# A change to a kernel

A Trainium2 kernel in raw Bass. Each change is traced through the code before it is run; then its result is given, and at the end why.

## The inputs

From the reference program:

~~~python
kernel_name = 'mk_lm_tower_d2_tok_ids256_r4_881ea7'
~~~

The reference program's inputs, by name, type and shape:

~~~text
x: int32 [16, 128]
L0_tok_emb: float32 [64, 128]
L0_tok_W_upd: float32 [128, 128]
L0_tok_b_upd: float32 [128]
L0_tok_W_f: float32 [128, 128]
L0_tok_b_f: float32 [128]
L0_tok_decay_param: float32 [1]
L0_tok_norm_g: float32 [128]
L0_tok_norm_b: float32 [128]
L0_tok_cms_ln_g: float32 [4, 128]
L0_tok_cms_ln_b: float32 [4, 128]
L0_tok_cms_W1: float32 [4, 128, 512]
L0_tok_cms_b1: float32 [4, 512]
L0_tok_cms_W2: float32 [4, 512, 128]
L0_tok_cms_b2: float32 [4, 128]
L0_tok_head_W: float32 [128, 64]
L0_tok_head_b: float32 [64]
L0_attn_slow_W: float32 [1296, 64]
L0_attn_out_W: float32 [64, 256]
L0_attn_ln_g: float32 [64]
L0_attn_ln_b: float32 [64]
L0_ffn_Wr: float32 [64, 8]
L0_ffn_br: float32 [8]
L0_ffn_W1: float32 [8, 64, 128]
L0_ffn_b1: float32 [8, 128]
L0_ffn_W2: float32 [8, 128, 64]
L0_ffn_b2: float32 [8, 64]
L0_ffn_gamma: float32 [64]
L0_ffn_beta: float32 [64]
L1_attn_Wqk: float32 [128, 64]
L1_attn_Wv: float32 [64, 64]
L1_attn_Wpos: float32 [8, 3]
L1_attn_bpos: float32 [8]
L1_attn_Wproj: float32 [64, 64]
L1_attn_bproj: float32 [64]
L1_attn_gating: float32 [8]
L1_ffn_gamma: float32 [64]
L1_ffn_beta: float32 [64]
L1_ffn_Wr: float32 [64, 8]
L1_ffn_br: float32 [8]
L1_ffn_W1: float32 [8, 64, 128]
L1_ffn_b1: float32 [8, 128]
L1_ffn_W2: float32 [8, 128, 64]
L1_ffn_b2: float32 [8, 64]
~~~

## The kernel

This version passes the check below. Parts that the changes do not touch are left out, as marked.

~~~python
from contextlib import ExitStack
import concourse.bass as bass
from concourse import mybir
ALU = mybir.AluOpType
ACT = mybir.ActivationFunctionType
F32 = mybir.dt.float32
I32 = mybir.dt.int32
AX_X = mybir.AxisListType.X
EPS = 1e-5
P = 128
T = 16
DT = 128
NL = 4
VOC = 64
D = 64
NH, DH = 8, 32
HB = NH * DH
E, FF = 8, 128
HD = D // NH
CH = 4
NC = T // CH
NU = NL * NC
N = T * P
GB = 8
NG = P // GB
# ... lines 26 to 28 left out
NS = 4
NW = 7
ROWS = [("norm_g", DT), ("norm_b", DT), ("b2", NL * DT), ("b_upd", DT), ("b_f", DT), ("head_b", VOC), ("decay", 1),
# ... lines 32 to 43 left out
        self.eng, self.sem, self.n = eng, sem, 0
# ... lines 45 to 47 left out
    def settle(self):
        self.eng.wait_ge(self.sem, self.n)
# ... lines 50 to 64 left out
def helds_of(t):
    return [(i, r0, r1) for i, (x, r0, r1) in enumerate(HELDS) if x == t]
def unit(w):
    return divmod(w, NC)
def build(nc, a):
    ROW, NROW = offsets(ROWS)
    COL, NCOL = offsets(COLS)
    with ExitStack() as ctx:
# ... lines 73 to 76 left out
        bank = [ctx.enter_context(nc.psum_tensor(f"bank{i}", [P, 512], F32)) for i in range(8)]
        rows = sb("rows", [P, NROW])
        cols = sb("cols", [P, NCOL])
        ident = sb("ident", [P, P])
        ones = sb("ones", [P, P])
# ... lines 82 to 84 left out
        WA = sb("weights", [P, 2 * NL * 4 * DT])
# ... lines 86 to 88 left out
        w1f = WA[:, 0:NL * 4 * DT]
        w2f = WA[:, NL * 4 * DT:2 * NL * 4 * DT]
# ... lines 91 to 95 left out
        SX = sb("sx", [P, 5 * HB + 2 * NH + 1024 + T * D])
        sloww = SX[:, 0:5 * HB + 2 * NH]
        xa = SX[:, 1296:2320].rearrange("p (k n) -> p k n", k=2)
        outw = sb("outw", [P, 2, D])
        wr = [sb(f"wr_{k}", [P, E]) for k in range(2)]
        def row(name, n=None, parts=P):
            lo, hi = ROW[name]
            return rows[0:parts, lo:hi]
        def col(name, k=0, parts=P):
            lo = COL[name][0]
# ... lines 106 to 108 left out
        XS = sb("xs", [P, T * DT + 1024 + 192])
        X = XS[:, 0:T * DT].rearrange("p (t d) -> p t d", t=T)
        stats = sb("stats", [P, 4, CH, 6])
        mv = sb("mv", [P, 4, CH, 2])
        rstd = sb("rstd", [P, 4, CH])
        xT = XS[:, T * DT:T * DT + 1024].rearrange("p (k n) -> p k n", k=2)
        G = sb("G", [P, 8, 512])
        decay = sb("decay", [P, 4])
# ... lines 117 to 144 left out
        smallv = sb("smallv", [P, 8, 32])
# ... lines 146 to 149 left out
        tok = KKf[:, 0:N].bitcast(I32)
# ... lines 151 to 155 left out
        emb, utab, embf = (RKf[0:VOC, DT * k:DT * k + DT] for k in range(3))
        embT = RKf[:, 3 * DT:3 * DT + VOC]
        wupd, wf = (RKf[:, DT * k:DT * k + DT] for k in (4, 5))
        UVf = UV[:].rearrange("p t n h -> p (t n h)")
        xn_tok = UVf[:, 4096:5120].rearrange("p (k t d) -> p k t d", k=2, t=CH)
# ... lines 161 to 169 left out
        sexp = KKf[:, 0:2048].rearrange("p (k h n) -> p k h n", k=2, h=NH)
# ... lines 171 to 173 left out
        pick = ident[:].rearrange("p (h k) -> p h k", k=32)[:, :, 0:HD + 1]
# ... lines 175 to 179 left out
        smax = RKf[:, 1408:1408 + 2 * NH].rearrange("p (k h) -> p k h", k=2)
# ... lines 181 to 189 left out
        m16 = sb("m16", [P, T])
        m4 = sb("m4", [P, NH // 2])
        lower = sb("lower", [P, E, E])
# ... lines 193 to 213 stand in the diff
        block = ctx.enter_context(nc.Block())
        LN = [("norm", 0), ("norm", 1), ("tok", 0), ("norm", 2), ("tok", 1), ("norm", 3), ("tok", 2), ("tok", 3)]
        LN += [("tok", w) for w in range(NC, NU)]
# ... lines 217 to 220 left out
        LNI = {k: i for i, k in enumerate(LN)}
# ... lines 222 to 241 left out
        def rstd_pool(pool, ch, key, n):
# ... lines 243 to 247 left out
            pool.tensor_tensor(rstd[:, k, 0:n], rstd[:, k, 0:n], neghalf[:, 0:n], ALU.pow).then_inc(s["ln_rstd"], 1)
        def rstd_twice(pool, ch, key, n):
# ... lines 250 to 252 left out
            ch(pool.tensor_scalar(rstd[:, k, 0:n], mv[:, k, 0:n, 1], 1.0 + EPS, EPS * EPS, ALU.mult, ALU.add))
            ch.settle()
            pool.tensor_tensor(rstd[:, k, 0:n], rstd[:, k, 0:n], neghalf[:, 0:n], ALU.pow).then_inc(s["ln_rstd"], 1)
        def norm_stats(dve, ch, key, tiles):
            i = LNI[key]
# ... lines 258 to 261 left out
            for j in range(len(tiles)):
                last = dve.bn_aggr(mv[:, k, j, :], stats[:, k, j, :])
# ... lines 264 to 266 left out
        def norm_apply(dve, key, tiles, outs):
            i = LNI[key]
            k = i % 4
            dve.wait_ge(s["ln_var"], i + 1)
            dve.wait_ge(s["ln_rstd"], i + 1)
            for j, (x, o) in enumerate(zip(tiles, outs)):
                last = dve.tensor_scalar(o, x, mv[:, k, j, 0:1], rstd[:, k, j:j + 1], ALU.subtract, ALU.mult)
            return last
        def relay(eng, g, j):
# ... lines 276 to 295 stand in the diff
            for t, n in ((w1, "w1"), (w2, "w2"), (headw[:], "headw")):
                sp.dma_start(t, a[n]).then_inc(s["load_mlp"], 16)
            sp.dma_start(sloww[0:D], a["sloww"]).then_inc(s["load_attn"], 16)
            sp.dma_start(outw[:], a["outw"]).then_inc(s["load_attn"], 16)
            for k in range(2):
                sp.dma_start(wr[k][0:D], a[f"wr_{k}"]).then_inc(s["load_experts"], 16)
# ... lines 302 to 308 stand in the diff
            for k in range(2):
                for t, n in ((ew1[k][0:D], "ew1"), (ew2[k][:], "ew2"), (eb2[k][:], "eb2")):
                    sp.dma_start(t, a[f"{n}_{k}"]).then_inc(s["load_experts"], 16)
            for t, n in ((wq[:, 0:D], "wq"), (wq[:, D:P], "wq"), (wk[:, 0:D], "wk"), (wk[:, D:P], "wk"),
                         (wv[0:D], "wv"), (wproj[0:D], "wproj")):
                sp.dma_start(t, a[n]).then_inc(s["load_experts"], 16)
            for c in range(NC - 1):
                sp.wait_ge(s["sum_done"], 2 * c + 2)
                sp.dma_start(a["out"][:, CH * c:CH * c + CH, :], H[:, CH * c:CH * c + CH, :]).then_inc(s["stored"], 16)
            sp.wait_ge(s["sum_done"], T // 2 - 1)
            sp.dma_start(a["out"][:, T - CH:T - 2, :], H[:, T - CH:T - 2, :]).then_inc(s["stored"], 16)
            sp.wait_ge(s["out_done"], 1)
            sp.dma_start(a["out"][:, T - 2:, :], H[:, T - 2:, :]).then_inc(s["stored"], 16)
            sp.wait_ge(s["stored"], 16 * (NC + 1))
        @block.gpsimd
        def _(pool):
            ch = Chain(pool, s["pool_chain"])
            ch(pool.memset(ident[:], 0.0))
            ch(pool.memset(ones[:], 1.0))
# ... lines 328 to 345 left out
            pool.wait_ge(s["load_rows"], 48)
# ... lines 347 to 355 left out
            def prepare(w):
# ... lines 357 to 361 left out
                pool.tensor_tensor(xb_tok[:, c], X[:, CH * c:CH * c + CH, :],
                                   b2[:, i, :].unsqueeze(1).broadcast_to([P, CH, DT]), ALU.add).then_inc(s["xb_ready"], 1)
            def row_scale(t):
# ... lines 365 to 368 left out
                pool.tensor_tensor(uv, uv, bsum[:, t].rearrange("p k h -> p (k h)").unsqueeze(2)
                                   .broadcast_to([P, 2 * NH, DH]), ALU.mult).then_inc(s["row_ready"], 1)
            def held(t):
                row_scale(t)
                ch.settle()
                for i, r0, r1_ in helds_of(t):
                    R = r1_ - r0
                    if i >= 4:
                        pool.wait_ge(s["held_mm"], i - 3)
                    pool.wait_ge(s["upd_done"], r1_)
                    out = PH[:, i % 4, 0:2 * HB * R].rearrange("p (r g j) -> p r g j", r=R, j=DH)
                    u = UV[:, r0:r1_].rearrange("p r n (h j) -> p r (n h) j", j=DH)
                    co = C[:, t, 0:2 * NH, r0:r1_].rearrange("p c r -> p r c").unsqueeze(3)\
                        .broadcast_to([P, R, 2 * NH, DH])
                    pool.tensor_tensor(out, u, co, ALU.mult).then_inc(s["held_p"], 1)
            def queries(t):
                part = queries_of(t)
                if part:
                    cq = C[:, t, 2 * NH:KD * NH, 0:t + 1]
                    pool.wait_ge(s["query_row"], t + 1)
                    ch(pool.tensor_tensor(cq, cq, rsum[:, t, 2, :].unsqueeze(2).broadcast_to([P, NH, t + 1]), ALU.mult))
                    ch.settle()
                for i, r0, r1_ in part:
# ... lines 392 to 394 left out
                    pool.wait_ge(s["upd_done"], r1_)
                    out = PQ[:, i % 4, 0:HB * R].rearrange("p (r h j) -> p r h j", r=R, h=NH)
                    u = UV[:, r0:r1_, 0].rearrange("p r (h j) -> p r h j", h=NH)
                    co = C[:, t, 2 * NH:KD * NH, r0:r1_].rearrange("p c r -> p r c").unsqueeze(3)\
                        .broadcast_to([P, R, NH, DH])
                    pool.tensor_tensor(out, u, co, ALU.mult).then_inc(s["query_p"], 1)
            rstd_pool(pool, ch, ("norm", 0), CH)
            affine(0)
            for c in range(NC):
# ... lines 404 to 409 stand in the diff
            pool.wait_ge(s["x_mm"], NC)
            for k in range(6):
                last = pool.memset(feat[k][:, :, T, :], 1.0)
# ... lines 413 to 418 left out
                ch(pool.memset(w[D:P], 0.0))
            pool.memset(sloww[D:P], 0.0).then_inc(s["pad"], 1)
            pool.wait_ge(s["pad"], 1)
            ch.settle()
            for w in range(NC, NU):
                prepare(w)
                rstd_pool(pool, ch, ("tok", w), CH)
            for c in range(NC):
                rstd_twice(pool, ch, ("a", c), CH)
            for c in range(NC):
                k = LNI[("a", c)] % 4
                r = slice(CH * c, CH * c + CH)
                full = [P, CH, D]
                once = smallv[:, c, 0:CH]
                ch(pool.tensor_scalar(once, mv[:, k, :, 1], EPS, None, ALU.add))
                ch.settle()
                ch(pool.tensor_tensor(once, once, neghalf[:, 0:CH], ALU.pow))
                ch(pool.tensor_tensor(XN[:, r, :], H[:, r, :], mv[:, k, :, 0].unsqueeze(2).broadcast_to(full), ALU.subtract))
                ch.settle()
                ch(pool.tensor_tensor(XN[:, r, :], XN[:, r, :], once.unsqueeze(2).broadcast_to(full), ALU.mult))
                ch.settle()
                pool.wait_ge(s["a_norm"], c + 1)
                pool.tensor_tensor(H[:, r, :], H[:, r, :], XN[:, r, :], ALU.add).then_inc(s["a_hx"], 1)
            pool.wait_ge(s["a_hx"], NC)
# ... lines 443 to 449 stand in the diff
            pool.wait_ge(s["sums_done"], 1)
            row_scale(0)
            for t in range(1, T):
                if t == CH:
# ... lines 454 to 466 stand in the diff
            for c in range(NC):
                rstd_pool(pool, ch, ("f0", c), CH)
            pool.wait_ge(s["x_norm"], NC)
            for k in range(2):
                pool.tensor_tensor(b2x[:, k], eb2[k][:].unsqueeze(1).broadcast_to([P, T, D]),
                                   m16[:].unsqueeze(2).broadcast_to([P, T, D]), ALU.mult).then_inc(s["b2x_ready"], 1)
# ... lines 473 to 476 left out
            pool.tensor_tensor(rel2, rel, rel, ALU.mult).then_inc(s["p_rel"], 1)
            def weighted(r):
                for t in r:
                    if t >= NW:
                        pool.wait_ge(s["x_down"], t - NW + 1)
                    pool.tensor_tensor(w2w[:, t % NW], ew2[0][:], wts[:, t].unsqueeze(2).broadcast_to([P, E, D]),
                                       ALU.mult).then_inc(s["w2w_ready"], 1)
            def second_norm(c):
                rstd_pool(pool, ch, ("d", c), CH)
                r = slice(CH * c, CH * c + CH)
                pool.wait_ge(s["d_norm"], c + 1)
                pool.tensor_tensor(H[:, r, :], H[:, r, :], row("bproj").unsqueeze(1).broadcast_to([P, CH, D]),
# ... lines 489 to 491 left out
            for c in range(NC):
# ... lines 493 to 497 left out
                ch(pool.tensor_tensor(yb, yb, row("gamma0").unsqueeze(1).broadcast_to([P, CH, D]), ALU.mult))
                ch.settle()
                ch(pool.tensor_tensor(yb, yb, row("beta0").unsqueeze(1).broadcast_to([P, CH, D]), ALU.add))
# ... lines 501 to 513 left out
                    ch.settle()
                h = H[:, 2 * p:2 * p + 2, :]
                pool.tensor_tensor(h, h, y[:, :, 0], ALU.add).then_inc(s["sum_done"], 1)
# ... lines 517 to 523 stand in the diff
                act.wait_ge(s["tok_T"], w + 1)
                if w >= 2:
                    act.wait_ge(s["tok_up"], 4 * (w - 1))
                act.activation(xT[:, w % 2, :], bank[0][:], ACT.Identity, bias=col("ln_b", i),
                               scale=col("ln_g", i)).then_inc(s["tok_hT"], 1)
            def gelus(w):
                i, c = unit(w)
                for f in range(4):
# ... lines 532 to 534 left out
                    act.activation(G[:, 4 * (w % 2) + f, :], up_bank(f)[:], ACT.Gelu,
                                   bias=col("b1", 4 * i + f)).then_inc(s["tok_gelu"], 1)
            def head(c):
# ... lines 538 to 542 left out
                act.activation(xT[:, c % 2, :], bank[0][:], ACT.Copy).then_inc(s["head_xT"], 1)
            def normalised(c):
                act.wait_ge(s["a_T"], c + 1)
                act.activation(oG[0:D, 512 * c:512 * c + 512].rearrange("p (g t b) -> p t g b", g=NG, t=CH),
                               bank[0][0:D, :].rearrange("p (t b g) -> p t g b", t=CH, g=NG), ACT.Identity,
                               bias=col("aln_b", parts=D), scale=col("aln_g", parts=D)).then_inc(s["a_oG"], 1)
                act.activation(oT[0:D, 512 * c:512 * c + 512], bank[0][0:D, :], ACT.Identity, bias=col("aln_b", parts=D),
                               scale=col("aln_g", parts=D)).then_inc(s["a_oT"], 1)
# ... lines 551 to 557 left out
            def save_values(t):
                act.wait_ge(s["uv_mm"], t + 1)
                act.activation(UV[:, t].rearrange("p n h -> p (n h)"), uv_bank(t)[:], ACT.Copy).then_inc(s["uv_saved"], 1)
            def read_keys(t):
                act.wait_ge(s["rk_sub"], t + 1)
                act.activation(RK[:, t, :], kdd[:, t % 2, :], ACT.Exp).then_inc(s["rk_exp"], 1)
            def turned_keys(c, n):
                act.wait_ge(s["rk_T"], 2 * c + n + 1)
                act.activation(feat[4 + n][:, :, CH * c:CH * c + CH, :].rearrange("p g t b -> p t g b"),
                               bank[7][:].rearrange("p (t b g) -> p t g b", t=CH, g=NG), ACT.Copy)                    .then_inc(s["rk_turned"], 1)
            def grams(g):
                for k in range(2):
                    for j in range(2):
                        h = 4 * k + j
                        act.wait_ge(s["gram_mm"], NH * g + h + 1)
                        if g >= NS:
                            relayed(act, g % NS, g // NS)
                        if g == NS - 1:
                            act.wait_ge(s["a_hx"], NC)
                        act.activation(stage[g % NS][:, :, h::NH, :].rearrange("p b k s -> p k b s"),
                                       bank[h][:, 0:KD * GB * SL].rearrange("p (k s b) -> p k b s", k=KD, s=SL),
                                       ACT.Copy).then_inc(s["gram_act"], 1)
            def held_out(t):
                act.wait_ge(s["held_mm"], helds_of(t)[-1][0] + 1)
                if t >= 2:
                    act.wait_ge(s["held_T"], t - 1)
                act.activation(accT[:], held_sum[:], ACT.Copy).then_inc(s["held_saved"], 1)
            def state(t):
                act.wait_ge(s["read_mm"], reads_of("rec", t)[-1][0] + 1)
                if t >= 2:
                    act.wait_ge(s["o_mm"], t - 1)
                act.activation(hsT[:, t % 2, :], h_bank(t)[:, 0:HB], ACT.Copy).then_inc(s["hs_saved"], 1)
            def exponentials(t):
# ... lines 591 to 598 stand in the diff
                if w + 1 < NU:
                    evict_T(w + 1)
            for c in range(1, NC):
# ... lines 602 to 622 left out
            bt = beta[:].rearrange("p t n h -> p (t n h)")
            act.activation(bt, bt, ACT.Exp, scale=-1.0).then_inc(s["beta_exp"], 1)
            for n in range(2):
# ... lines 626 to 631 stand in the diff
                    exponentials(t)
                if t and t + 1 < T:
                    held_out(t + 1)
                state(t)
            def experts(k, c):
# ... lines 637 to 641 left out
                if k == 0:
                    act.activation(dst, src, ACT.Copy).then_inc(s["x_xT"], 1)
                else:
                    act.activation(dst, src, ACT.Identity, bias=col("beta1", parts=D),
                                   scale=col("gamma1", parts=D)).then_inc(s["x_xT"], 1)
            def expert_gelus(k, c, e0=0, e1_=E):
                x = NC * k + c
                for e in range(e0, e1_):
# ... lines 650 to 652 left out
                    act.activation(G2[x % 2][:, e, :], bank[2 + e % 2][:], ACT.Gelu,
                                   bias=col(f"eb1{k}", e)).then_inc(s["x_gelu"], 1)
            act.wait_ge(s["mean_mm"], 1)
            act.activation(meanT[:], bank[7][0:D, 0:T], ACT.Copy, scale=1.0 / P).then_inc(s["mean_ready"], 1)
            experts(0, 0)
            for j in range(3):
                act.wait_ge(s["r_sub"], j + 1)
                act.activation(rsel[0:T, j, :], rsel[0:T, j, :], ACT.Exp).then_inc(s["r_exp"], 1)
# ... lines 661 to 663 left out
            act.activation(wtsT[:], bank[7][:, 256:384], ACT.Copy).then_inc(s["wT_ready"], 1)
            experts(0, 1)
            for c in range(NC):
# ... lines 667 to 670 left out
                if c == 1:
                    act.wait_ge(s["p_sub"], 1)
                    act.activation(plog, plog, ACT.Exp).then_inc(s["p_exp"], 1)
                    act.activation(gate[:, 0, :], row("gating"), ACT.Exp, scale=-1.0).then_inc(s["gate_exp"], 1)
# ... lines 675 to 678 left out
            def take_x(c):
                act.wait_ge(s["d_T"], c + 1)
                if c:
                    act.wait_ge(s["d_v"], c)
                act.activation(xa[0:D, 0, :], bank[0][0:D, :], ACT.Copy).then_inc(s["d_xT"], 1)
            def queries(c, h0, h1):
                act.wait_ge(s["d_q"], c + 1)
                for h in range(h0, h1):
                    act.activation(qd[c % 2][:, h, :], bank[1][:], ACT.Copy,
                                   scale=m4[:, h:h + 1]).then_inc(s["d_qd"], 1)
            def take_keys(c):
                act.wait_ge(s["d_k"], c + 1)
                act.activation(kz[c % 2], bank[0][:], ACT.Copy).then_inc(s["d_kcopy"], 1)
            def take_values(c):
                act.wait_ge(s["d_v"], c + 1)
                act.activation(vaug[c % 2][:, :, :, 0:HD], bank[1][:, 0:CH * D].rearrange("p (t h d) -> p t h d", t=CH, h=NH),
                               ACT.Copy).then_inc(s["d_vcopy"], 1)
            def take_attended(c):
                act.wait_ge(s["at_T"], c + 1)
                act.activation(xa[0:D, 1, :], bank[0][0:D, :], ACT.Copy).then_inc(s["at_xT"], 1)
            def take_positions(c):
                act.wait_ge(s["pos_mm"], c + 1)
                if c:
                    act.wait_ge(s["comb_done"], c)
                act.activation(att2.rearrange("p t (h d) -> p t h d", h=NH),
                               bank[1][:, 0:CH * D].rearrange("p (h t d) -> p t h d", h=NH, t=CH),
                               ACT.Copy).then_inc(s["pos_saved"], 1)
            def save_values_T(p):
                act.wait_ge(s["av_mm"], 2 * p + 2)
                if p >= 2:
                    act.wait_ge(s["av_back"], p - 1)
                act.activation(avT[:, p % 2, :], bank[6][:], ACT.Copy).then_inc(s["av_saved"], 1)
            def take_turned(t):
                for g in range(2):
                    act.wait_ge(s["s_T"], 2 * t + g + 1)
                    if t >= 2:
                        act.wait_ge(s["av_mm"], t - 1)
                    act.activation(pexp[:, t % 2, 4 * g:4 * g + 4, :].rearrange("p h n -> p (h n)"), bank[4 + g][:],
                                   ACT.Copy).then_inc(s["p_ready"], 1)
# ... lines 718 to 722 left out
            for t in range(T):
                c, j = divmod(t, CH)
                if t:
                    take_turned(t - 1)
# ... lines 727 to 737 stand in the diff
                    take_positions(c - 1)
                if j == 3 and c and t < T - 1:
                    take_attended(c - 1)
# ... lines 741 to 750 left out
            def save_weights(h):
                act.wait_ge(s["wT_mm"], 2 + h)
                r = slice(D * h, D * h + D)
                act.activation(wtsT[r, :], bank[6][r, 0:P], ACT.Copy).then_inc(s["wT_ready"], 1)
            def router_exp(h):
                act.wait_ge(s["rl_read"], 1 + h)
                r = rsel[:, 8 * h:8 * h + 8, :]
                act.activation(r, r, ACT.Exp).then_inc(s["rl_exp"], 1)
# ... lines 759 to 773 left out
            expert_gelus(1, 2)
            save_weights(1)
            expert_gelus(1, 3)
# ... lines 777 to 783 stand in the diff
                pe.wait_ge(s["onehot_ready"], c + 1)
                if c >= 2:
                    pe.wait_ge(s["mem_ready"], c - 1)
                mm(bank[4 + c % 2][:], utab[:], onehot[:, 512 * c:512 * c + 512],
                   start=True, stop=True).then_inc(s["u_mm"], 1)
            def embed(c):
                pe.wait_ge(s["mem_ready"], c + 1)
                if c == 0:
                    pe.wait_ge(s["tables_ready"], 2)
                    pe.wait_ge(s["load_emb"], 32)
# ... lines 794 to 797 left out
                for j in range(CH):
                    mm(o[j], onehot[:, t[j]], embf[:], start=(j == 0), stop=False, skip_group_check=True)
                for j in range(CH):
# ... lines 801 to 807 stand in the diff
                    last = nc.tensor.transpose(bank[0][:, P * j:P * j + P], xn_tok[:, w % 2, j, :], ident[:])
                last.then_inc(s["tok_T"], 1)
            def up(w):
# ... lines 811 to 1064 left out
            def bias(k):
# ... lines 1066 to 1070 left out
            pe.wait_ge(s["load_experts"], 16 * 14)
            pe.wait_ge(s["pad"], 2)
# ... lines 1073 to 1077 left out
            mm(bank[7][0:T, 96:96 + E], ones[0:T, 0:T], rout[0:T, 0, :], start=True, stop=True).then_inc(s["load_mm"], 1)
# ... lines 1079 to 1086 left out
            bias(0)
# ... lines 1088 to 1103 left out
            def scores(t):
                n = slice(P * (t % CH), P * (t % CH) + P)
                q_, k_ = qd[t // CH % 2], kz[t // CH % 2]
                if t % CH == 0:
                    pe.wait_ge(s["d_qd"], NH // 2 * (t // CH + 1))
# ... lines 1109 to 1115 stand in the diff
                low.then_inc(s["s_mm0"], 1)
                high.then_inc(s["s_mm1"], 1)
            def turn_scores(t):
                pe.wait_ge(s["s_exp"], t + 1)
                for g in range(2):
                    if t:
                        pe.wait_ge(s["p_ready"], 2 * (t - 1) + g + 1)
                    for j in range(4):
                        last = tr(bank[4 + g][:, P * j:P * j + P], sexp[:, t % 2, 4 * g + j, :], ident[:])
                    last.then_inc(s["s_T"], 1)
            def values(t):
                pe.wait_ge(s["p_ready"], 2 * t + 2)
                j = t % CH
                if j == 0:
                    pe.wait_ge(s["d_vcopy"], t // CH + 1)
                if t and t % 2 == 0:
                    pe.wait_ge(s["av_saved"], t // 2)
# ... lines 1133 to 1136 left out
                last.then_inc(s["av_mm"], 1)
            def values_back(p):
                pe.wait_ge(s["av_saved"], p + 1)
# ... lines 1140 to 1146 left out
                last.then_inc(s["av_back"], 1)
            def turn_input(c):
                pe.wait_ge(s["d_norm"], c + 1)
                if c:
                    pe.wait_ge(s["d_kcopy"], c)
# ... lines 1152 to 1155 left out
                last.then_inc(s["d_T"], 1)
            def project_qk(c):
                pe.wait_ge(s["d_xT"], c + 1)
# ... lines 1159 to 1276 left out
        def _(dve):
            ch = Chain(dve, s["dve_chain"])
            dve.wait_ge(s["consts"], 1)
            def one_hot(c):
# ... lines 1281 to 1283 left out
                dve.tensor_scalar(onehot[:, r], tok[0:VOC, r], iota_f[0:VOC, 0:1], None, ALU.is_equal)\
                    .then_inc(s["onehot_ready"], 1)
            def keeps(c):
                r = slice(512 * c, 512 * c + 512)
                ch(dve.tensor_scalar(keep[:, r], tok[:, r], 0.0, decay[:, 2:3], ALU.is_equal, ALU.max))
                ch.settle()
                ch(dve.memset(keep[:, r].rearrange("p (t q) -> p t q", t=CH)[:, :, 0], 0.0))
# ... lines 1291 to 1297 stand in the diff
            dve.wait_ge(s["decay_exp"], 1)
            ch(dve.tensor_scalar(decay[:, 1:2], decay[:, 0:1], 1.0, None, ALU.add))
            ch.settle()
            ch(dve.reciprocal(decay[:, 2:3], decay[:, 1:2]))
            ch.settle()
            keeps(0)
            dve.wait_ge(s["load_emb"], 32)
            dve.tensor_tensor(embf[:], emb[:], row("b_f", parts=VOC), ALU.add).then_inc(s["tables_ready"], 1)
            def memory(c):
                dve.wait_ge(s["u_mm"], c + 1)
                dve.tensor_tensor_scan(memT[:, 512 * c:512 * c + 512], keep[:, 512 * c:512 * c + 512],
                                       bank[4 + c % 2][:], 0.0, ALU.mult, ALU.add).then_inc(s["mem_ready"], 1)
            def first_tiles(c):
                return [embed_bank(c)[:, DT * j:DT * j + DT] for j in range(CH)]
            def first_stats(c):
                dve.wait_ge(s["x_mm"], c + 1)
                norm_stats(dve, ch, ("norm", c), first_tiles(c))
            def first_apply(c):
                norm_apply(dve, ("norm", c), first_tiles(c), [xtmp[:, CH * c + j, :] for j in range(CH)])\
                    .then_inc(s["norm_scaled"], 1)
            def unit_tiles(w):
                i, c = unit(w)
                return [X[:, CH * c + j, :] for j in range(CH)]
            def unit_stats(w):
                i, c = unit(w)
                if i == 0:
                    dve.wait_ge(s["norm_done"], c + 1)
                else:
                    dve.wait_ge(s["tok_add"], w - NC + 1)
                norm_stats(dve, ch, ("tok", w), unit_tiles(w))
            def unit_norm(w):
                if w >= 2:
                    dve.wait_ge(s["tok_T"], w - 1)
                norm_apply(dve, ("tok", w), unit_tiles(w), [xn_tok[:, w % 2, j, :] for j in range(CH)])\
                    .then_inc(s["tok_norm"], 1)
# ... lines 1333 to 1384 left out
            def sums(t0, t1):
                r = slice(t0, t1)
                ch(dve.reciprocal(rsum[:, r].rearrange("p t k h -> p t (k h)"), C[:, r, :, T]))
                ch.settle()
                ch(dve.tensor_tensor(bsum[:, r], beta[:, r], rsum[:, r, 0:2, :], ALU.mult))
                ch.settle()
                dve.tensor_tensor(bsum2[:, r], bsum[:, r], rsum[:, r, 0:2, :], ALU.mult).then_inc(s["sums_done"], 1)
# ... lines 1392 to 1401 left out
                    dve.tensor_tensor(uv, uv, held_back[:], ALU.subtract).then_inc(s["upd_done"], 1)
                else:
                    dve.tensor_copy(smallv[:, 6, 0:1], rsum[:, 0, 0, 0:1]).then_inc(s["upd_done"], 1)
# ... lines 1405 to 1421 left out
            def read_coefficients(t):
# ... lines 1423 to 1435 left out
                sums = ch.n
# ... lines 1437 to 1453 left out
            def next_query(t):
                update(t)
                dve.wait_ge(s["upd_done"], t + 1)
# ... lines 1457 to 1487 left out
            first_stats(0)
            one_hot(3)
            keeps(3)
# ... lines 1491 to 1504 stand in the diff
                    unit_stats(w + NC)
                    unit_norm(w + NC)
            add(NU - 3)
# ... lines 1508 to 1533 left out
            ch(dve.reciprocal(beta[:], beta[:]))
            for g in range(NG):
                grams(g)
            dve.wait_ge(s["gram_act"], 4 * NG)
# ... lines 1538 to 1545 stand in the diff
            sub, mul, plus = ALU.subtract, ALU.mult, ALU.add
            tt = dve.tensor_tensor
            for k in range(2):
                ch(dve.memset(vaug[k][:, :, :, HD:HD + 1], 1.0))
                ch(dve.memset(vaug[k][:, :, :, HD + 1:], 0.0))
            dve.wait_ge(s["masks"], 2)
            tt(m4[:], m16[:, 0:4], m16[:, 12:16], plus).then_inc(s["m4_ready"], 1)
            dve.wait_ge(s["pad"], 1)
# ... lines 1554 to 1556 left out
            def rank2(x, sel, n, parts):
                shape = [parts, n, E, E]
                own, other = x.unsqueeze(3).broadcast_to(shape), x.unsqueeze(2).broadcast_to(shape)
                a_, b_ = (c[0:parts, 0:n * E * E].rearrange("p (t e f) -> p t e f", t=n, e=E) for c in (cmp1, cmp2))
                ch(tt(a_, other, own, ALU.is_gt))
                ch(tt(b_, other, own, ALU.is_equal))
                ch.settle()
                ch(tt(b_, b_, lower[0:parts].unsqueeze(1).broadcast_to(shape), mul))
                ch.settle()
                ch(tt(a_, a_, b_, plus))
                ch.settle()
                ch(dve.tensor_reduce(sel, a_, AX_X, plus))
# ... lines 1569 to 1571 left out
            def small_softmax(x, j, out):
# ... lines 1573 to 1575 left out
                dve.tensor_scalar(rsel[0:T, j, :], x, m, None, sub).then_inc(s["r_sub"], 1)
# ... lines 1577 to 1660 left out
            tt(plog, plog, comb[:, 0, 0:NH].unsqueeze(2).broadcast_to([P, NH, P]), sub).then_inc(s["p_sub"], 1)
            chunk = [range(CH * c, CH * c + CH) for c in range(NC)]
            def add_experts(c):
                for t in chunk[c]:
                    dve.wait_ge(s["x_down"], t + 1)
                    tt(YB[0][:, t, :], bank[4 + t % 2][:, 0:D], YB[0][:, t, :], plus).then_inc(s["y_read"], 1)
# ... lines 1667 to 1674 left out
            def d_apply(c):
                norm_apply(dve, ("d", c), [H[:, t, :] for t in chunk[c]], [XN[:, t, :] for t in chunk[c]]).then_inc(s["d_norm"], 1)
# ... lines 1677 to 1689 left out
            keep_ = gate[:, 3, :].unsqueeze(1).broadcast_to(th)
            cb = [comb[:, k, :].rearrange("p (t h) -> p t h", t=CH) for k in range(6)]
            ch.settle()
            def normalise(t):
                for g in range(2):
# ... lines 1695 to 1712 stand in the diff
                if c:
                    dve.wait_ge(s["at_T"], c)
                o = bank[7][:, 0:CH * NH * 9].rearrange("p (t h d) -> p t h d", t=CH, h=NH)
                ch(dve.reciprocal(cb[0], o[:, :, :, HD]))
                ch.settle()
                ch(tt(cb[1], cb[0], keep_, mul))
                ch.settle()
                full = [P, CH, NH, HD]
                ch(tt(att.rearrange("p t (h d) -> p t h d", h=NH), o[:, :, :, 0:HD], cb[1].unsqueeze(3).broadcast_to(full), mul))
                ch.settle()
                tt(att, att, att2, plus).then_inc(s["comb_done"], 1)
            def add_attended(c):
# ... lines 1725 to 1727 left out
                tt(hc, bank[0][:, 0:CH * D].rearrange("p (t d) -> p t d", t=CH), hc, plus).then_inc(s["d_add"], 1)
# ... lines 1729 to 1809 left out
def kernel(**inp):
# ... lines 1811 to 1815 left out
    rows = {
# ... lines 1817 to 1862 left out
~~~

## The check

Each version is built for the chip and then run in the instruction-level simulator with its race detector on. The run must end, and the outputs must be finite and agree with the reference within bounds. A version can fail by a data race, a semaphore race, a deadlock, NaN or inf, wrong values, a read of memory that it has not written, or a refusal by the build. The simulator fills memory that was never written with NaN and refuses most reads of bytes that still belong to an earlier tile.

## Change 1, to the kernel above

~~~diff
--- before.py
+++ after.py
@@ -193,21 +193,21 @@
         gate = sb("gate", [P, 4, NH])
         comb = sb("comb", [P, 6, CH * NH])
         s = {n: sem(n) for n in """
-            load_tok_0 load_tok_1 load_tables load_rows load_emb onehot_ready load_mlp load_attn load_experts stored
+            load_tok_0 load_tok_1 unit_first unit_shift load_tables load_update load_rows load_emb onehot_ready load_mlp load_attn load_experts stored
             consts dve_chain act_chain pool_chain
             ln_var ln_rstd decay_exp utab_mm tables_ready u_mm mem_ready x_mm norm_scaled norm_done
             xb_ready tok_norm tok_T tok_hT tok_up tok_gelu tok_down tok_add
             head_T head_xT head_mm head_add
             a_norm a_hx a_T a_oT a_oG pad feat_ones feat_mm feat_exp feat_done uv_mm uv_saved rk_mm rk_sub rk_exp rk_T rk_turned
             beta_exp beta_done
-            gram_mm gram_act gram_dve coef_0 coef_1 coef_2 coef_3 copy_0 copy_1 copy_2 copy_3 sums_done row_ready held_p held_mm upd_done
+            gram_mm gram_act gram_dve coef_0 coef_1 coef_2 coef_3 copy_0 copy_1 copy_2 copy_3 copy_last sums_done row_ready held_p held_mm upd_done
             read_p read_mm h_exp e_sub hs_saved
             held_saved held_T h_T query_row query_p query_mm o_mm o_add
             masks b2x_ready x_norm mean_mm mean_ready logit_mm r_sub r_exp r_prob load_mm r_spread
             spread_mm w_ready wT_mm wT_ready bias_mm base_ready w2w_ready x_T x_xT x_up x_gelu x_down y_read
             f1_norm f_affine m4_ready
             p_rel p_sub p_exp p_done p_T p_evict gate_exp
-            d_norm d_T d_xT d_q d_qd d_k d_kcopy d_v d_vcopy s_mm0 s_mm1 s_sub s_fold s_exp s_T p_ready av_mm av_saved av_back pos_mm pos_saved
+            d_norm d_T d_xT d_q d_qd d_k d_kcopy d_v d_vcopy s_mm0 s_mm1 s_sub s_exp s_T p_ready av_mm av_saved av_back pos_mm pos_saved
             comb_done at_T at_xT proj_mm d_add hb_ready
             e_norm rl_mm rl_read rl_exp sum_done out_done
             """.split()}
@@ -276,20 +276,18 @@
             b = NG * j + g
             eng.dma_start(CF[b:b + 1, 0:T * ROWC].rearrange("p (t x) -> p t x", t=T),
                           stage[g % NS][j:P:GB, j].rearrange("p c s -> p (c s)"))\
-                .then_inc(s[("coef", "copy")[j // (GB // 2)] + f"_{g % NS}"], 16)
+                .then_inc(s["coef_%d" % (g % NS) if j < 3 else "copy_last" if g == NG - 1 and j > 5 else "copy_%d" % (g % NS)], 16)
         def relayed(eng, x, n):
-            for q in ("coef", "copy"):
-                eng.wait_ge(s[f"{q}_{x}"], 16 * (GB // 2) * n)
+            last = x == (NG - 1) % NS and n == NG // NS
+            eng.wait_ge(s[f"coef_{x}"], 16 * 3 * n)
+            eng.wait_ge(s[f"copy_{x}"], 16 * ((GB - 3) * n - (2 if last else 0)))
+            if last:
+                eng.wait_ge(s["copy_last"], 32)
         @block.sync
         def _(sp):
             sp.dma_start(tok[:, 0:512], a["tok"][0:512].partition_broadcast(P)).then_inc(s["load_tok_0"], 16)
-            for t, n in ((embT, "embT"), (wupd, "wupd")):
-                sp.dma_start(t, a[n]).then_inc(s["load_tables"], 16)
             lo, hi = ROW["b_upd"][0], ROW["decay"][1]
-            sp.dma_start(rows[:, lo:hi], a["rows"][lo:hi].partition_broadcast(P)).then_inc(s["load_tables"], 16)
             sp.dma_start(tok[:, 512:], a["tok"][512:].partition_broadcast(P)).then_inc(s["load_tok_1"], 16)
-            for t, n in ((emb, "emb"), (wf, "wf")):
-                sp.dma_start(t, a[n]).then_inc(s["load_emb"], 16)
             sp.dma_start(rows[:, 0:lo], a["rows"][0:lo].partition_broadcast(P)).then_inc(s["load_rows"], 16)
             sp.dma_start(rows[:, hi:], a["rows"][hi:].partition_broadcast(P)).then_inc(s["load_rows"], 16)
             sp.dma_start(cols[:], a["cols"]).then_inc(s["load_rows"], 16)
@@ -302,7 +300,7 @@
             for g in range(NG):
                 sp.wait_ge(s["gram_act"], 4 * g + 4)
                 sp.wait_ge(s["gram_dve"], 4 * g + 4)
-                for j in range(0, GB // 2):
+                for j in range(0, 3):
                     relay(sp, g, j)
             for x in range(NS):
                 relayed(sp, x, len(range(x, NG, NS)))
@@ -404,6 +402,12 @@
                 if c + 1 < NC:
                     rstd_pool(pool, ch, ("norm", c + 1), CH)
                 rstd_pool(pool, ch, ("tok", c), CH)
+                k = LNI[("tok", c)] % 4
+                pool.wait_ge(s["ln_rstd"], LNI[("tok", c)] + 1)
+                ch(pool.tensor_tensor(smallv[:, c, 4:4 + CH], mv[:, k, :, 0], rstd[:, k, :], ALU.mult))
+                ch.settle()
+                pool.tensor_scalar(smallv[:, c, 0:CH], smallv[:, c, 4:4 + CH], -1.0, None, ALU.mult)\
+                    .then_inc(s["unit_shift"], 1)
                 if c + 1 < NC:
                     affine(c + 1)
                 prepare(c)
@@ -443,7 +447,7 @@
             for g in range(NG):
                 pool.wait_ge(s["gram_act"], 4 * g + 4)
                 pool.wait_ge(s["gram_dve"], 4 * g + 4)
-                for j in range(GB // 2, GB):
+                for j in range(3, 6 if g == NG - 1 else GB):
                     relay(pool, g, j)
             for x in range(NS):
                 relayed(pool, x, len(range(x, NG, NS)))
@@ -454,13 +458,6 @@
                     pool.wait_ge(s["sums_done"], 2)
                 held(t)
                 queries(t - 1)
-                if t == 1:
-                    pool.wait_ge(s["held_p"], helds_of(1)[-1][0] + 1)
-                    ch(pool.memset(w2f[D:P, 1152:1280], 0.0))
-                    ch(pool.memset(xa[D:P], 0.0))
-                    ch.settle()
-                    pool.memset(w1f[D:P, 0:2048], 0.0).then_inc(s["pad"], 1)
-                    pool.wait_ge(s["pad"], 2)
             queries(T - 1)
             pool.wait_ge(s["load_experts"], 16 * 14)
             pool.wait_ge(s["masks"], 2)
@@ -517,7 +514,13 @@
         @block.scalar
         def _(act):
             ch = Chain(act, s["act_chain"])
-            act.wait_ge(s["load_tables"], 48)
+            for t, n in ((embT, "embT"), (wupd, "wupd")):
+                act.dma_start(t, a[n]).then_inc(s["load_tables"], 16)
+            lo, hi = ROW["b_upd"][0], ROW["decay"][1]
+            act.dma_start(rows[:, lo:hi], a["rows"][lo:hi].partition_broadcast(P)).then_inc(s["load_update"], 16)
+            for t, n in ((emb, "emb"), (wf, "wf")):
+                act.dma_start(t, a[n]).then_inc(s["load_emb"], 16)
+            act.wait_ge(s["load_update"], 16)
             act.activation(decay[:, 0:1], row("decay"), ACT.Exp, scale=-1.0).then_inc(s["decay_exp"], 1)
             def evict_T(w):
                 i, c = unit(w)
@@ -591,8 +594,20 @@
                 act.wait_ge(s["e_sub"], t)
                 act.activation(bankER[:, t % 2, :], dd[:, t % 2, :], ACT.Exp).then_inc(s["h_exp"], 1)
             act.wait_ge(s["load_rows"], 48)
+            def unit_first(c):
+                k = LNI[("tok", c)] % 4
+                act.wait_ge(s["unit_shift"], c + 1)
+                if c >= 2:
+                    act.wait_ge(s["tok_T"], c - 1)
+                for j in range(CH):
+                    last = act.activation(xn_tok[:, c % 2, j, :], X[:, CH * c + j, :], ACT.Identity,
+                                          bias=smallv[:, c, j:j + 1], scale=rstd[:, k, j:j + 1])
+                last.then_inc(s["unit_first"], 1)
+            unit_first(0)
             evict_T(0)
             for w in range(NU):
+                if w + 1 < NC:
+                    unit_first(w + 1)
                 if w == NU - 1:
                     head(0)
                 gelus(w)
@@ -626,6 +641,16 @@
                 turned_keys(NC - 1, n)
             for g in range(NG):
                 grams(g)
+            act.wait_ge(s["gram_act"], 4 * NG)
+            act.wait_ge(s["gram_dve"], 4 * NG)
+            for j in (6, 7):
+                relay(act, NG - 1, j)
+            for x in range(NS):
+                relayed(act, x, len(range(x, NG, NS)))
+            zeros = ones[D:P, 0:1]
+            act.activation(w2f[D:P, 1152:1280], zeros.broadcast_to([D, 128]), ACT.Copy, scale=0.0)
+            act.activation(xa[D:P].rearrange("p k n -> p (k n)"), zeros.broadcast_to([D, 1024]), ACT.Copy, scale=0.0)
+            act.activation(w1f[D:P, 0:2048], zeros.broadcast_to([D, 2048]), ACT.Copy, scale=0.0).then_inc(s["pad"], 1)
             held_out(1)
             for t in range(T):
                 if t:
@@ -727,11 +752,7 @@
                 if t == T - 1:
                     take_attended(NC - 2)
                 act.wait_ge(s["s_sub"], 2 * t + 2)
-                for h in range(4, NH):
-                    last = act.activation(sexp[:, t % 2, h, :], bank[3][:, P * h - 512:P * h - 384], ACT.Exp,
-                                          bias=smax[:, t % 2, h:h + 1], scale=float(HD) ** -0.5)
-                last.then_inc(s["s_fold"], 1)
-                act.activation(sexp[:, t % 2, 0:4], sexp[:, t % 2, 0:4], ACT.Exp, scale=float(HD) ** -0.5).then_inc(s["s_exp"], 1)
+                act.activation(sexp[:, t % 2], sexp[:, t % 2], ACT.Exp, scale=float(HD) ** -0.5).then_inc(s["s_exp"], 1)
                 if t and t % 2 == 0:
                     save_values_T(t // 2 - 1)
                 if j == 0 and c:
@@ -777,7 +798,7 @@
         @block.tensor
         def _(pe):
             mm = nc.tensor.matmul
-            pe.wait_ge(s["load_tables"], 48)
+            pe.wait_ge(s["load_tables"], 32)
             mm(bank[0][0:VOC, 0:DT], embT[:], wupd[:], start=True, stop=True).then_inc(s["utab_mm"], 1)
             pe.wait_ge(s["tables_ready"], 1)
             def embed_update(c):
@@ -801,7 +822,10 @@
                     last = mm(o[j], memT[:, t[j]], wf[:], start=False, stop=True, skip_group_check=True)
                 last.then_inc(s["x_mm"], 1)
             def turn(w):
-                pe.wait_ge(s["tok_norm"], w + 1)
+                if w < NC:
+                    pe.wait_ge(s["unit_first"], w + 1)
+                else:
+                    pe.wait_ge(s["tok_norm"], w - NC + 1)
                 if w:
                     pe.wait_ge(s["tok_hT"], w)
                 for j in range(CH):
@@ -1109,7 +1133,6 @@
                     pe.wait_ge(s["d_kcopy"], t // CH + 1)
                 if t:
                     pe.wait_ge(s["s_sub"], 2 * t)
-                    pe.wait_ge(s["s_fold"], t)
                 for j in range(NH // 2):
                     low = mm(bank[2][:, P * j:P * j + P], q_[0:D, j, n], k_[0:D, n], start=True, stop=True)
                     high = mm(bank[3][:, P * j:P * j + P], q_[D:P, j, n], k_[D:P, n], start=True, stop=True)
@@ -1291,7 +1314,7 @@
                 ch.settle()
             one_hot(0)
             dve.wait_ge(s["utab_mm"], 1)
-            dve.wait_ge(s["load_tables"], 48)
+            dve.wait_ge(s["load_update"], 16)
             ch(dve.tensor_tensor(utab[:], bank[0][0:VOC, 0:DT], row("b_upd", parts=VOC), ALU.add))
             ch.settle()
             dve.memset(utab[0:1, :], 0.0).then_inc(s["tables_ready"], 1)
@@ -1491,14 +1514,16 @@
             first_apply(0)
             memory(3)
             first_stats(1)
+            unit_stats(0)
             first_apply(1)
-            for c in range(NC):
-                unit_stats(c)
-                if c + 2 < NC:
-                    first_stats(c + 2)
-                unit_norm(c)
-                if c + 2 < NC:
-                    first_apply(c + 2)
+            first_stats(2)
+            unit_stats(1)
+            first_apply(2)
+            first_stats(3)
+            unit_stats(2)
+            first_apply(3)
+            unit_stats(3)
+            dve.wait_ge(s["unit_first"], NC)
             for w in range(NU - NC + 1):
                 add(w)
                 if w + NC < NU:
@@ -1538,8 +1563,8 @@
             dve.wait_ge(s["gram_dve"], 4 * NG)
             ch(dve.memset(bankER[:, 0, :], 1.0))
             row_sums()
+            sums(CH, T)
             next_query(0)
-            sums(CH, T)
             for t in range(T):
                 step(t)
             out_add(T - 1)
@@ -1695,18 +1720,12 @@
                     x = bank[2 + g][:].rearrange("p (h m) -> p h m", h=4)
                     m = smax[:, t % 2, 4 * g:4 * g + 4]
                     dve.wait_ge(s[f"s_mm{g}"], t + 1)
-                    if g:
-                        if t >= 2:
-                            dve.wait_ge(s["s_exp"], t - 1)
-                        ch(dve.tensor_reduce(m, x, AX_X, ALU.max))
-                        ch.settle()
-                        dve.tensor_scalar(m, m, -(float(HD) ** -0.5), None, mul).then_inc(s["s_sub"], 1)
-                        return
                     ch(dve.tensor_reduce(m, x, AX_X, ALU.max))
-                    if t >= 2:
+                    if t >= 2 and g == 0:
                         dve.wait_ge(s["s_T"], 2 * (t - 1))
                     ch.settle()
-                    tt(sexp[:, t % 2, 0:4, :], x, m.unsqueeze(2).broadcast_to([P, 4, P]), sub).then_inc(s["s_sub"], 1)
+                    tt(sexp[:, t % 2, 4 * g:4 * g + 4, :], x, m.unsqueeze(2).broadcast_to([P, 4, P]), sub)\
+                        .then_inc(s["s_sub"], 1)
             def mix(c):
                 dve.wait_ge(s["av_back"], 2 * c + 2)
                 dve.wait_ge(s["pos_saved"], c + 1)
~~~

### Trace

1. Hunks in order.
 - Semaphores: adds unit_first, unit_shift, load_update, copy_last; drops s_fold.
 - relay/relayed: coef takes j<3, copy takes j 3..7, and copy_last takes j 6,7 of g=15.
 - SP: the embT, wupd, emb, wf and update-row loads leave. SP relays j 0..2.
 - Pool: writes smallv[:, c, 0:8] for each c and increments unit_shift. It relays j 3..7, or 3..5 at g=15, and the pad memsets leave.
 - ACT: issues the moved loads, runs unit_first into xn_tok, relays j 6,7, writes the pad zeros, and does one Exp over all of sexp[:, t%2].
 - PE: load_tables 32; turn waits on unit_first or tok_norm; the s_fold wait goes.
 - DVE: load_update wait, new order of stats and applies, sums before next_query, new normalise.

2. Relay counts. NG=16, NS=4, GB=8. Slot 3 serves g=3,7,11,15. Per trip coef gets 3*16=48 and copy gets 5*16=80. At g=15 copy_3 gets only j=3,4,5. Its total is 15+3=18 increments of 16, and `(GB - 3) * n - 2` = 18 for n=4. copy_last gets 32, as waited. `last` is x==3 and n==4, and the in-loop calls reach only n=3. Each of these semaphores has one issuing engine. ACT waits gram_act 64 and gram_dve 64 before its relay, so stage[3] is complete. The counts agree.

3. Moved loads. PE needs embT and wupd: two loads, 32. DVE reads b_upd and ACT reads decay after load_update 16. b_f lies in the same row range, and its DVE read follows that wait. emb and wf are still counted by load_emb 32. Each group of transfers has its own full count to wait for, and ACT may issue hardware-generated DMAs.

4. Pad zeros. `zeros = ones[D:P, 0:1]` is [64,1], broadcast along the free axis. Copy with scale 0.0 on 1.0 gives 0. The widths 128, 1024 and 2048 match the removed memsets. pad goes 1 (pool) then 2 (ACT). Can ACT's increment meet a wait for 1 first? ACT waited a_hx 4 in grams(3), and pool makes those increments after its own pad wait, so the order is fixed. PE's pad 2 wait still sees both. The removed block sat behind held_p. Whether any alias of those columns is still read then depends on left-out views. ACT has passed both gram counts and every relay, so stage readers are covered.

5. Scores. normalise(t): g=0 waits s_T 2(t-1), which is both groups of turn_scores(t-2). At t=2 that is 2, at t=15 it is 28. g=1 follows on the same in-order engine, so sexp[:, t%2, 4:8] is free as well. PE's scores(t) waits s_sub 2t, meaning both banks were read by DVE. ACT no longer reads bank 3 here, so the s_fold wait has nothing left to guard. ACT waits s_sub 2t+2 and exponentiates [P,8,128]. The value exp(scale*(x-m)) is unchanged. This closes.

6. sums(CH,T) earlier. The first sums_done increment is needed by pool's wait for 1; it and this call are both on DVE. next_query(0) comes after and needs nothing from the wait for 2. No cycle appears.

7. Statistics order. LN indices: norm0=0, norm1=1, tok0=2, norm2=3, tok1=4, norm3=5, tok2=6, tok3=7. DVE now does stats n0,n1,t0,n2,t1,n3,t2,t3, which matches. Pool does n0, then (n1,t0), (n2,t1), (n3,t2), t3, also matching. For c=0 pool needs unit_stats(0), which needs norm_done 1 from affine(0). For c=2 it needs unit_stats(2), norm_done 3, from affine(2) at c=1. No deadlock shows in these lines. ACT's unit_first(3) waits tok_T 2, and turn(1) needs unit_first 2 and tok_hT 1, both earlier on ACT.

8. unit_first values. smallv[:, c, 0:4] = -(mean*rstd), used as bias with scale rstd: x*rstd - mean*rstd is the old result. Pool waits ln_rstd before its own rstd read and settles between the two small ops. xn_tok slot c%2 waits tok_T c-1. For w>=4, tok_norm runs 1,2,.. and turn waits w-3. DVE waits unit_first 4 before add(0) changes X and before slot 0 is reused by tok4.

9. Slot reuse inside the first four units. k = i % 4 gives tok0 slot 2 and tok2 slot 2. mv slot 2: pool's shift read has settled before affine(1) and affine(2). unit_stats(2) waits norm_done 3, and if affine on pool makes that increment, the mv read is ordered.

10. rstd slot 2 has a different reader: ACT's unit_first(0), through `scale=rstd[:, k, j:j + 1]`, ending with unit_first 1. The next writer is pool's rstd_pool(("tok", 2)). Does anything make pool wait for unit_first 1? The printed pool loop has no such wait. The ln_var 7 it needs comes from DVE, whose `dve.wait_ge(s["unit_first"], NC)` stands after unit_stats(3), too late. In the old version the reader was DVE's unit_norm(0), placed before unit_stats(2), so ln_var carried the order. That edge is gone.

11. Indirect edges. unit_first 1 is consumed by PE turn(0). Through PE, Pool or DVE would inherit it only if a PE increment from turn(0) on is waited on before Pool's `rstd` write for tok2. The only PE count there is x_mm, up to 4 in first_stats(3). embed(3) needs mem_ready 4, and memory(3) already precedes first_stats(1), so embeds can all come before turn(0). The PE call order is left out. The five left-out lines of rstd_pool match in number the three of rstd_twice plus one op and a settle, which leaves little space for a wait.

12. In time, ACT's four short activations probably end before pool completes two affine passes, so values would likely be right. The missing order would be seen only by the race detector.

13. Weighing: relays, scores, loads and pads hold. The one open fault is rstd slot 2, read by ACT for tok0 and rewritten by pool for tok2 with no printed semaphore path. It would be met early in the run. Only a left-out PE order with turn(0) before embed(3) would close it. The forecast is a data race, with substantial doubt from that unseen order.

Verdict before the run: it fails with a data race (chance of passing: 48 in 100).

### Result

The version failed with a data race.

~~~text
RaceCondition: Single-core race (core 0)
WRITE(rstd) without proper synchronization with prior op READ(rstd) which is Activation instruction #7, but this WRITE is only synchronized with Activation instructions through #6.
Prior Instruction I-1052 : ACT Activation wait:S[unit_shift]>=1 out=[dt.float32@UV_set+4096:[[8192, 128], [1, 128]]] in=[dt.float32@xs_set:[[3264, 128], [1, 128]], dt.float32@smallv_set:[[256, 128], [1, 1]], dt.float32@rstd_set+8:[[16, 128], [1, 1]], 0] func=ActivationFunctionType.Identity 
Current Instruction I-246 :  PL TensorScalarPtr wait:S[ln_var]>=7 out=[dt.float32@rstd_set+8:[[16, 128], [1, 4]]] in=[dt.float32@mv_set+17:[[32, 128], [2, 4]], 0.00001] op0=AluOpType.add reverse0=False op1=AluOpType.bypass reverse1=False apply_transpose=False is_tensor_scalar_addr=False is_scalar_tensor_tensor=False is_tensor_tensor_scan=False negate_second_output=False  update:S[pool_chain]++1
~~~

## Trying a fix

Step 10 found it. I-1052 is `unit_first(0)` on ACT reading `rstd` slot 2 for tok 0. I-246 is the pool's first write there for tok 2, with only `ln_var` 7 awaited. A wait for `unit_first` 1 must precede that write; no other early slot repeats the slip.

~~~diff
--- before.py
+++ after.py
@@ -402,4 +402,6 @@
                 if c + 1 < NC:
                     rstd_pool(pool, ch, ("norm", c + 1), CH)
+                if c == 2:
+                    pool.wait_ge(s["unit_first"], 1)
                 rstd_pool(pool, ch, ("tok", c), CH)
                 k = LNI[("tok", c)] % 4
~~~

The pool now writes tok 2's `rstd` only after ACT's four reads for tok 0. `unit_first` 1 needs only `unit_shift` 1, made at c = 0, so no cycle arises, and ACT alone increments the semaphore. Slots 0 and 3 are next rewritten after DVE's wait for `unit_first` 4. The main doubt is a later fault that this early one hid, most likely in the pad zeros over left-out aliases. Chance of passing: 66 in 100.

The patched version passed the check.

The run confirms that Pool's wait for `unit_first` 1 cures the fault; the patched version was not run on a chip. Only Pool's run-ahead at c = 2 is given up; a DVE wait before `unit_stats(2)` would also carry the order. "`unit_first` 1 needs only `unit_shift` 1" is false: ACT first passes `act.wait_ge(s["load_rows"], 48)` too. The doubt about pad aliases was a guess at left-out lines.

## Why change 1 failed

The deciding rule, from the Trainium skill's architecture page, is that engines synchronise only through semaphores and unsynced access is a real hazard. Before the change the tok 0 reader was `unit_norm(0)` on DVE, issued before `unit_stats(2)`, so the count that Pool awaited carried the order. On a chip where ACT lags behind Pool, ACT could scale by values that are wholly or partly rewritten; no chip was run.

The trace in hindsight. Step 10 decided it and holds. Recounted: indices 2 and 6 share slot 2, copy_3 totals 15+3=18, `s_T` is 2 at t=2 and 28 at t=15.

Step 11 rested on the left-out PE order and on the five unseen lines of `rstd_pool`; the message settles that neither orders this pair. Step 12's timing is a guess that no run shown tests. Step 13's "Only" is too narrow, since a wait in the left-out lines of `rstd_pool`, which step 11 had considered, would also have closed the gap.

Step 9 relied on the unseen `affine` for `norm_done`. The patched version adds no wait on DVE there and passed, so the check found that `mv` read ordered. Step 4's aliases remain unseen in the print, but the patched version keeps those writes and the check found no fault in them.

To carry over. When a consumer moves to another engine, list every rotating slot it reads, including small scale and bias operands, and find the wait that orders that read before the slot's next writer; the old consumer's queue order no longer counts.
